# A change to a kernel

A Trainium2 kernel in raw Bass. Each change is traced through the code before it is run; then its result is given, and at the end why.

## The inputs

The reference program's inputs, by name, type and shape:

~~~text
x: float32 [3125, 128]
src: int32 [53125]
dst: int32 [53125]
L0_gnn_Mw: float32 [3, 128, 256]
L0_gnn_Mb: float32 [3, 128]
L0_gnn_Uw: float32 [3, 128, 1664]
L0_gnn_Ub: float32 [3, 128]
L0_gnn_bn_g: float32 [3, 128]
L0_gnn_bn_b: float32 [3, 128]
L0_gnn_mix_w: float32 [3, 128, 128]
L0_gnn_mix_b: float32 [3, 128]
L0_gnn_ln_g: float32 [3, 128]
L0_gnn_ln_b: float32 [3, 128]
~~~

## The kernel

This version passes the check below. Parts that the changes do not touch are left out, as marked.

~~~python
import math
import concourse.bass as bass
from concourse import mybir
from contextlib import ExitStack
FP32 = mybir.dt.float32
BF16 = mybir.dt.bfloat16
I32 = mybir.dt.int32
ALU = mybir.AluOpType
ACT = mybir.ActivationFunctionType
AX = mybir.AxisListType
P = 128
class Signal:
    def __init__(self, sem, per_layer, before=0):
        self.sem, self.per_layer, self.before = sem, per_layer, before
    def at(self, layer, k):
        return layer * self.per_layer + (self.before + k)
class Chain:
    def __init__(self, eng, sem):
        self.eng, self.sem, self.n = eng, sem, 0
    def step(self, ins):
        ins.then_inc(self.sem, 1)
        self.n += 1
    def wait(self):
        self.eng.wait_ge(self.sem, self.n)
    def restart(self):
        if self.n:
            self.wait()
            self.eng.sem_clear(self.sem)
            self.n = 0
def slot_plan(n_nodes, n_edges, n_tiles):
    mean = (n_edges - n_nodes) / n_nodes
    tail, law, beyond = 1.0, math.exp(-mean), []
    for k in range(4 * int(mean) + 64):
        tail -= law
        beyond.append(n_nodes * max(tail, 0.0))
        law *= mean / (k + 1)
    plan = []
    for t in range(n_tiles):
        most = 0.05 if t == 0 else P * t
        plan.append(next(k for k, b in enumerate(beyond) if b <= most))
    return [max(k, 8) for k in plan[::-1]], beyond
def ranks_over(beyond, n_nodes, k):
    if k >= len(beyond):
        return 0
    return math.ceil(beyond[k] + 2 * math.sqrt(beyond[k] * (1 - beyond[k] / n_nodes)))
def build(nc, x, src, dst, w_p, b_p, w_q, w_h, w_u, w_mix, v_cols, out):
    N, D = x.shape
    L = w_mix.shape[0]
    E = src.shape[0]
    T = -(-N // P)
    NP = T * P
    LAST = N - (T - 1) * P
    PADS = NP - N
    EP, EC = 125, E // 125
    HC = 25
    HCH = EC // HC
    assert EC == HC * HCH and HCH == 17
    PLAN, BEYOND = slot_plan(N, E, T)
    KW = PLAN[T - 1]
    LENT = PLAN[0]
    PLAN[T - 1] = KW - LENT
    assert PADS and PLAN[T - 1] > 0
    FEW = P - 16
    SHARED = {}
# ... lines 65 to 68 left out
    OWN_K = PLAN[T - 1]
# ... lines 70 to 91 left out
    NOV = -(-filled // P)
    OWN = {}
# ... lines 94 to 100 left out
    NL = T - 1 + len(SHARED[T - 1])
    STRIDE = HCH
    LEAD = STRIDE - 1
    WL = KW + LEAD
    NW = -(-(E // STRIDE + 1) // 16) * 16
    SHIFTS = [(16, KW), (8, KW + 7), (4, KW + 3), (2, KW + 1), (1, KW)]
    RW = D + KW + 4
    NODE, DEG, ARCS, START = (KW + i for i in range(4))
    BATCHES = [(0, 3), (3, 7), (7, 12), (12, 18), (18, T)]
    SP_LEN = STRIDE * (NW - 1) + WL
    BINS = -(-(KW + 4) // 4) * 4
    BB = BINS // 2
    assert BB * T <= 512
    GW = 4
    GROUPS, own_slots, shared_slots = [], [], []
    TOP_SHARED = len(SHARED[T - 1])
    EARLY = {6 + 2 * i: (lo, min(lo + GW, TOP_SHARED)) for i, lo in enumerate(range(0, TOP_SHARED, GW))}
    PLAN_T = PLAN[:T - 1] + [OWN_K]
    AT = range(T - 11, T - 3)
    WIDE = range(T - 7, T - 3)
    assert all(PLAN_T[t] - 1 >= (18 if t in WIDE else 16) for t in AT)
    AHEAD_OF = (0, 1, 3, 2)
# ... lines 123 to 148 left out
    NG = len(GROUPS)
    R = 14
    W = 2 * D + 1
# ... lines 152 to 158 left out
    AHEAD = [n for n, g in enumerate(GROUPS) if g[1] == -2]
    END = {tile_groups[t][-1]: t for t in range(T)}
    CLOSE = {tile_groups[t][-1]: t for t in range(T - 1)}
    FAR = T - 4
    SIZES = [3, 3] + [4] * ((T - 6) // 4) + [(T - 6) % 4] * ((T - 6) % 4 > 0)
    NC = len(SIZES)
    CH = [(T - sum(SIZES[:c + 1]), SIZES[c]) for c in range(NC)]
    SPANS = [(t, t + 4) for t in range(0, T - 5, 4)] + [(T - 5, T - 2), (T - 2, T - 1), (T - 1, T)]
    SPAN_OF = {hi - 1: (i, lo) for i, (lo, hi) in enumerate(SPANS)}
    chunk_of = {t: c for c, (t0, nt) in enumerate(CH) for t in range(t0, t0 + nt)}
    tiles_done = [sum(nt for _, nt in CH[:c]) for c in range(NC)]
    INV_N = 1.0 / N
    BN_EPS, LN_EPS, STD_EPS, SLOPE, DELTA = 1e-5, 1e-5, 1e-30, 0.01, 4.0
    ctx = ExitStack()
    with ctx:
        def sb(name, shape, dt=FP32):
            return ctx.enter_context(nc.sbuf_tensor(name, shape, dt))
        def sem(name):
            return ctx.enter_context(nc.semaphore(name))
        src_pad = nc.dram_tensor("src_pad", [SP_LEN], I32).ap()
        windows = nc.dram_tensor("windows", [NW, WL], I32).ap()
        rank_dram = nc.dram_tensor("rows_by_rank", [NP, RW], FP32).ap()
        p0_table = nc.dram_tensor("p_by_node", [NP, W], FP32).ap()
        p_table = nc.dram_tensor("p_by_rank", [NP, 2 * D], FP32).ap()
        wide = sb("wide_ident", [P, LAST + P])
        ident, shift = wide[:, LAST:], wide[:, 0:P]
# ... lines 185 to 218 left out
        amp = sb("amp", [P, T])
        att = sb("att", [P, T])
        x_r = sb("x_r", [P, T, D])
        hT = sb("hT", [P, NP])
# ... lines 223 to 226 left out
        G = sb("G", [P, R, GW, W])
        G_flat = G[:, :, :, :].rearrange("p r k f -> p (r k f)")
        def carver(flat, size):
            taken = [0]
            def carve(n):
                at = taken[0]
                taken[0] += n
                assert taken[0] <= size
                return flat[:, at:at + n]
            return carve
# ... lines 237 to 268 left out
        w_u_sb = sb("w_u_sb", [P, 4, 3 * D])
        w_sum = sb("w_sum", [P, 3 * D])
        w_own = sb("w_own", [P, 3 * D])
# ... lines 272 to 298 left out
        aggT = sb("aggT", [P, 2, 4 * D])
        u_sb = sb("u_sb", [P, 2, D])
# ... lines 301 to 305 left out
        ps = ctx.enter_context(nc.psum_tensor("ps", [P, 8, 512], FP32))
# ... lines 307 to 318 left out
        def transfers(n):
            t = GROUPS[n][0]
            return 16 * sum(len(OWN[t, s]) + sum(p[:2] == (t, s) for p in PARTS) for s in shared_slots[n])
# ... lines 322 to 384 left out
        s_need = sem("chunks_needed")
        begun = Signal(sem("tiles_begun"), T - 1)
        summed = Signal(sem("tiles_summed"), T)
        lent_sums = Signal(sem("lent_sums_copied"), 1)
        lent_extremes = Signal(sem("lent_extremes_copied"), 1)
        lent_moved = Signal(sem("lent_rows_moved"), 1)
        mean_sq = Signal(sem("squared_means"), T)
        low_ready = Signal(sem("extremes_ready"), T)
        var_ready = Signal(sem("variance_ready"), T)
        std_ready = Signal(sem("deviation_ready"), T)
        agg_turned = Signal(sem("aggregates_turned"), T)
        agg_copied = Signal(sem("aggregates_copied"), T)
        z_done = Signal(sem("update_products"), T)
        z_copied = Signal(sem("update_first_part"), T)
        u_ready = Signal(sem("update_ready"), T)
        u_turned = Signal(sem("update_turned"), T)
        u_copied = Signal(sem("update_copied"), T)
        bn_scaled = Signal(sem("mix_weights_scaled"), 1)
        bn_ready = Signal(sem("bn_folded"), 1)
        bn_var = Signal(sem("bn_variance"), 1)
        s_bnlog = sem("bn_log")
        bn_sd = Signal(sem("bn_inverse_deviation"), 1)
        bias_ps = Signal(sem("mix_bias_product"), 1)
        bias_ready = Signal(sem("mix_bias_ready"), 1)
        mixed = Signal(sem("mixed"), NC)
# ... lines 410 to 433 left out
        def rows_out(c):
            return 16 * sum(CH[i][1] for i in range(c % 2, c + 1, 2))
        block = ctx.enter_context(nc.Block())
        def hot(t):
            return slice(t * P, (t + 1) * P)
        def cols(c):
            t0, nt = CH[c]
            return slice(t0 * P, (t0 + nt) * P)
        def mix_bank(l, c):
            return c % 2 * (6 if l < L - 1 else 4)
        def over_bins(ap):
            return ap.rearrange("p (q f) -> p q f", q=2)
        @block.sync
        def _(sp):
# ... lines 448 to 481 left out
            def of_layer(w, l):
                return w[l]
            def update_weights(l):
                sp.dma_start(w_u_sb[:, :, :], of_layer(w_u, l)).then_inc(s_wu, 16)
                sp.dma_start(w_q_sb[:, :], of_layer(w_q, l)).then_inc(s_wu, 16)
                sp.dma_start(w_h_sb[:, :], of_layer(w_h, l)).then_inc(s_wu, 16)
            def mix_weights(l):
                sp.dma_start(w_mix_sb[:, :], of_layer(w_mix, l)).then_inc(s_wa, 16)
                sp.dma_start(v_sb[:, :], of_layer(v_cols, l)).then_inc(s_wa, 16)
# ... lines 491 to 500 left out
            def shared_rows(l):
                sp.wait_ge(shared_in.sem, shared_in.at(l, 16 * NOV))
                if l == 0:
                    sp.wait_ge(s_firstp, 16 * NC)
                else:
                    sp.wait_ge(p_stored.sem, p_stored.at(l - 1, 16 * NC))
                for n, (t, _, _, _) in enumerate(GROUPS):
                    if not shared_slots[n]:
                        continue
                    if n >= R:
                        sp.wait_ge(dve_used.sem, dve_used.at(l, n - R + 1))
                        if l == 0:
                            sp.wait_ge(rank_kept.sem, rank_kept.at(l, kept_to[n - R]))
                    for i, s in enumerate(shared_slots[n]):
                        at = own_slots[n] + i
                        for lo, hi in OWN[t, s]:
                            sp.dma_start(G[lo:hi, n % R, at, 0:2 * D], p_table[t * P + lo:t * P + hi, :])\
                                .then_inc(brought[n].sem, 16)
                        for _, _, lo, hi, _, c, o in (p for p in PARTS if p[:2] == (t, s)):
                            sp.dma_start(G[lo:hi, n % R, at, 0:2 * D], shared[o:o + hi - lo, c, 0:2 * D])\
                                .then_inc(brought[n].sem, 16)
            for l in range(L - 1):
                sp.wait_ge(p_added.sem, p_added.at(l, 0))
                sp.dma_start(w_p_sb[:, :], w_p[l + 1]).then_inc(s_wc, 16)
                sp.dma_start(b_p_sb[:, :], b_p[l + 1:l + 2, :].to_broadcast([P, D])).then_inc(s_wc, 16)
                shared_rows(l)
                sp.wait_ge(z_done.sem, z_done.at(l, T))
                update_weights(l + 1)
                for c, (t0, nt) in enumerate(CH):
                    sp.wait_ge(p_copied.sem, p_copied.at(l, c + 1))
                    if 2 <= c <= NC - 2:
                        sp.wait_ge(p_stored.sem, p_stored.at(l, 16 * c))
                    sp.dma_start(p_table[t0 * P:(t0 + nt) * P, :].rearrange("(t p) f -> p t f", p=P),
                                 base[:, t0:t0 + nt, TOP:SQR + 1, :].rearrange("p t a d -> p t (a d)"))\
                        .then_inc(p_stored.sem, 16)
                sp.wait_ge(negpart.sem, negpart.at(l, NC))
                mix_weights(l + 1)
            shared_rows(L - 1)
            for c in (NC - 2, NC - 1):
                sp.wait_ge(f_out[c % 2], rows_out(c))
        @block.gpsimd
        def _(pool):
# ... lines 543 to 545 left out
            g.iota(digit_row[:, :, :], [[1, P], [0, 1]], base=0, channel_multiplier=0,
                   allow_small_or_imprecise_dtypes=True).then_inc(s_digrow, 1)
            pool.wait_ge(s_digrow, 1)
            pool.sem_inc(s_const, 1)
# ... lines 550 to 592 left out
            for b, (t0, t1) in enumerate(BATCHES):
                for t in range(t0, t1):
                    g.indirect_dma_start(win_i[:, t, :], None, windows,
                                         bass.IndirectOffsetOnAxis(ap=row_i[:, t:t + 1], axis=0),
                                         bounds_check=NW - 1, oob_is_err=False).then_inc(s_wing[b], 16)
            pool.wait_ge(s_info, 1)
            pool.wait_ge(s_xn, 32)
# ... lines 600 to 680 left out
        def _(pe):
            mm = nc.tensor.matmul
            cnt = ps[:, 0, 0:T]
            def count(b, first, last, cnt=cnt):
                for c in range(HC):
                    ins = mm(cnt, hot_lo[:, b, :, c], hot_hi[:, b, :, c],
                             start=first and c == 0, stop=last and c == HC - 1)
                return ins
# ... lines 689 to 713 left out
            for q in range(2):
                mm(ps[:, 2 + q, 0:BB * T], before_b[:, :], hb[:, q, :], start=True, stop=True)
                ins = mm(ps[:, 4 + q, 0:BB * T], ones_b[:, :], hb[:, q, :], start=True, stop=True)
            ins.then_inc(s_places, 1)
            pe.wait_ge(s_info, 1)
            pe.wait_ge(s_xn, 32)
            pe.wait_ge(s_wc, 32)
            for s in range(NC + 1):
                if s < NC:
# ... lines 723 to 725 left out
                    for i in range(nt):
                        ins = nc.tensor.transpose(ps[:, s % 2, i * D:(i + 1) * D], rows[:, t0 + i, 0:D], ident[:, :])
                    ins.then_inc(s_nT, 1)
                c = s - 1
                if c >= 0:
# ... lines 731 to 737 left out
                    for i in range(nt):
                        ins = mm(ps[:, 2 + c % 2, i * D:(i + 1) * D], uT[:, hot(t0 + i)], w_p_sb[:, :],
                                 start=False, stop=i == nt - 1)
                    ins.then_inc(s_np, 1)
            pe.wait_ge(s_idx, 1)
            nc.tensor.transpose(ps[0:T, 4, 0:P], small[:, 3, :], ident[:, :]).then_inc(s_gT, 1)
            pe.wait_ge(s_most, 1)
            nc.tensor.transpose(ps[0:1, 5, 0:T], extra_t[:, :], ident[0:T, 0:T]).then_inc(s_mostT, 1)
            def project(l, c):
                t0, nt = CH[c]
                if c == 0:
                    pe.wait_ge(s_wc, 32 * (l + 2))
                pe.wait_ge(h_ready.sem, h_ready.at(l, c + 1))
                if c >= 2:
                    pe.wait_ge(p_added.sem, p_added.at(l, c - 1))
                for i in range(nt):
                    ins = mm(ps[:, 4 + c % 2, i * D:(i + 1) * D], hT[:, hot(t0 + i)], w_p_sb[:, :],
                             start=True, stop=True)
                ins.then_inc(p_ps.sem, 1)
            pe.wait_ge(s_xr, 16)
            pe.wait_ge(s_extra, 1)
            for s in range(NC + 1):
                if s < NC:
# ... lines 761 to 763 left out
                    for i in range(nt):
                        ins = nc.tensor.transpose(ps[:, s % 2, i * D:(i + 1) * D], x_r[:, t0 + i, :], ident[:, :])
                    ins.then_inc(s_xT, 1)
                if s >= 1:
                    project(-1, s - 1)
            def own_weights(l):
                pe.wait_ge(w_summed.sem, w_summed.at(l, 1))
                mm(ps[:, 5, 0:3 * D], w_q_sb[:, :], w_sum[:, :], start=True, stop=True).then_inc(w_turned.sem, 1)
            def weight_sums(l):
                pe.wait_ge(s_wc, 32 * (l + 2))
                pe.wait_ge(w_ready.sem, w_ready.at(l, 1))
                mm(ps[:, 5, 0:D], ones_d[:, :], w_p_sb[:, :], start=True, stop=True).then_inc(p_shift.sem, 1)
            def lend(l):
                if l < L - 1:
                    pe.wait_ge(p_low.sem, p_low.at(l, 1))
                pe.wait_ge(lent_sums.sem, lent_sums.at(l, 1))
                mm(ps[:, 5, 0:2 * D], shift[0:PADS, :], base[0:PADS, 0, S1:S2 + 1, :].rearrange("p a d -> p (a d)"),
                   start=True, stop=True)
                pe.wait_ge(lent_extremes.sem, lent_extremes.at(l, 1))
                for i, own in ((2, TOP), (3, LOW)):
                    mm(ps[:, 5, i * D:(i + 1) * D], shift[0:PADS, :], base[0:PADS, 0, own, :],
                       start=True, stop=False)
                    ins = mm(ps[:, 5, i * D:(i + 1) * D], ident[0:LAST, :], base[0:LAST, T - 1, own, :],
                             start=False, stop=True)
                ins.then_inc(lent_moved.sem, 1)
            def idle_products(count):
                for _ in range(count):
                    mm(ps[:, 6, :], ident[:, :], hT[:, 0:4 * D], start=True, stop=True)
            def centre_input(l, c):
                if c >= 2:
                    pe.wait_ge(normed.sem, normed.at(l, c - 1))
                mm(ps[:, 3 - c % 2, 0:CH[c][1] * D], centre[:, :], hT[:, cols(c)], start=True, stop=False)
            def give_input(c):
                t0, nt = CH[c]
                if c >= 2:
                    pe.wait_ge(f_done, tiles_done[c - 1])
                mm(ps[:, 6 + c % 2, 0:nt * D], ident[:, :], x_r[:, t0:t0 + nt, :].rearrange("p t d -> p (t d)"),
                   start=True, stop=False)
            def update_last(l):
                t, z = T - 1, ps[:, 4, 0:3 * D]
                parts = (ps[:, 1, 0:2 * D], ps[:, 0, 0:2 * D])
                pe.wait_ge(base_ready.sem, base_ready.at(l, NC))
                pe.wait_ge(u_ready.sem, u_ready.at(l, t))
                mm(z, hT[:, hot(t)], w_own[:, :], start=True, stop=False)
                pe.wait_ge(dve_used.sem, dve_used.at(l, tile_groups[t][-6] + 1))
                for c in range(2):
                    centre_input(l, c)
                idle_products(1)
                pe.wait_ge(dve_used.sem, dve_used.at(l, tile_groups[t][-5] + 1))
                idle_products(2)
                pe.wait_ge(dve_used.sem, dve_used.at(l, tile_groups[t][-4] + 1))
                idle_products(1)
                pe.wait_ge(dve_used.sem, dve_used.at(l, tile_groups[t][-3] + 1))
                idle_products(1)
                pe.wait_ge(dve_used.sem, dve_used.at(l, tile_groups[t][-2] + 1))
                idle_products(1)
                pe.wait_ge(agg_copied.sem, agg_copied.at(l, t))
                pe.wait_ge(low_ready.sem, low_ready.at(l, t + 1))
                for i in range(2):
                    ins = nc.tensor.transpose(parts[0][:, i * D:(i + 1) * D],
                                              agg[:, t % 2, i * D:(i + 1) * D], ident[:, :])
                ins.then_inc(half_turned.sem, 1)
                mm(ps[:, 6, 0:2 * D], ident[:, :], hT[:, 0:2 * D], start=True, stop=True)
                pe.wait_ge(std_ready.sem, std_ready.at(l, t + 1))
                for i in range(2):
                    ins = nc.tensor.transpose(parts[1][:, i * D:(i + 1) * D],
                                              agg[:, t % 2, (2 + i) * D:(3 + i) * D], ident[:, :])
                ins.then_inc(agg_turned.sem, 1)
                pe.wait_ge(half_copied.sem, half_copied.at(l, 1))
                for i in range(4):
                    if i == 2:
                        pe.wait_ge(agg_copied.sem, agg_copied.at(l, t + 1))
                    ins = mm(z, aggT[:, t % 2, i * D:(i + 1) * D], w_u_sb[:, i, :], start=False, stop=i == 3)
                ins.then_inc(z_done.sem, 1)
            def turn(l, t):
                pe.wait_ge(std_ready.sem, std_ready.at(l, t + 1))
                pe.wait_ge(low_ready.sem, low_ready.at(l, t + 1))
                if t >= 1:
                    pe.wait_ge(agg_copied.sem, agg_copied.at(l, t))
                for i in range(4):
                    ins = nc.tensor.transpose(ps[:, 2, i * D:(i + 1) * D],
                                              agg[:, t % 2, i * D:(i + 1) * D], ident[:, :])
                ins.then_inc(agg_turned.sem, 1)
            def update(l, t):
                z = ps[:, 4, 0:3 * D]
                if t == 0:
                    pe.wait_ge(w_ready.sem, w_ready.at(l, 1))
                if t == 0 or chunk_of[t] < chunk_of[t - 1]:
                    pe.wait_ge(base_ready.sem, base_ready.at(l, NC - chunk_of[t]))
                if t >= 1:
                    pe.wait_ge(u_ready.sem, u_ready.at(l, t))
                mm(z, hT[:, hot(t)], w_own[:, :], start=True, stop=False)
                pe.wait_ge(agg_copied.sem, agg_copied.at(l, t + 1))
                for i in range(4):
                    ins = mm(z, aggT[:, t % 2, i * D:(i + 1) * D], w_u_sb[:, i, :], start=False, stop=i == 3)
                ins.then_inc(z_done.sem, 1)
            def turn_update(l, t):
                pe.wait_ge(u_ready.sem, u_ready.at(l, t + 1))
                if t >= 1:
                    pe.wait_ge(u_copied.sem, u_copied.at(l, t))
                nc.tensor.transpose(ps[:, 7, 0:D], u_sb[:, t % 2, :], ident[:, :]).then_inc(u_turned.sem, 1)
            def rank_bounds():
                pe.wait_ge(s_sorted, 1)
                pe.wait_ge(agg_copied.sem, agg_copied.at(0, AT[-1] + 1))
                nc.tensor.transpose(ps[0:4, 2, 0:P], least_of[:, :], ident[:, :]).then_inc(s_leastT, 1)
                pe.wait_ge(s_least, 1)
                nc.tensor.transpose(ps[0:1, 2, P:P + 4], least_t[:, :], ident[0:4, 0:4]).then_inc(s_leastR, 1)
                pe.wait_ge(s_need, 1)
            def stage_a(l):
                own_weights(l)
                for t in range(T):
# ... lines 875 to 882 left out
                        if t >= 2:
                            turn_update(l, t - 2)
                        if t == FAR:
                            turn_update(l, t - 1)
                            update(l, t)
                            turn_update(l, t)
                    elif t < T - 1:
                        turn(l, t)
                        update(l, t)
                        turn_update(l, t)
                    else:
                        update_last(l)
                        turn_update(l, t)
                        idle_products(2 if l < L - 1 else 1)
                        if l == L - 1:
                            give_input(0)
                    if t == 1:
                        lend(l)
            def mix(l, c):
                w = CH[c][1] * D
                if c >= 2:
                    pe.wait_ge(biased.sem, biased.at(l, c - 1))
                mm(ps[:, mix_bank(l, c), 0:w], w_mix_bn[:, :], uT[:, cols(c)], start=True, stop=True).then_inc(mixed.sem, 1)
            def variances(l, c):
                w = CH[c][1] * D
                pe.wait_ge(csq.sem, csq.at(l, c + 1))
                if c >= 1:
                    pe.wait_ge(ln_log.sem, ln_log.at(l, c))
                mm(ps[:, 1, 0:w], ones_d[:, :], cb[:, 1, c % 2, 0:w], start=True, stop=True).then_inc(var_ps.sem, 1)
            def centre_rows(l, c):
                y = ps[:, 3 - c % 2, 0:CH[c][1] * D]
                pe.wait_ge(leaked.sem, leaked.at(l, c + 1))
                mm(y, centre[:, :], cb[:, 0, c % 2, 0:CH[c][1] * D], start=False, stop=True).then_inc(centred.sem, 1)
            def turn_rows(l, c):
                t0, nt = CH[c]
                y = ps[:, 6 + c % 2, 0:nt * D]
                pe.wait_ge(h_ready.sem, h_ready.at(l, c + 1))
                for i in range(nt):
                    ins = mm(y[:, i * D:(i + 1) * D], hT[:, hot(t0 + i)], ident[:, :], start=False, stop=i == nt - 1)
                ins.then_inc(f_turned, 1)
            def fold_bias(l):
                pe.wait_ge(bn_ready.sem, bn_ready.at(l, 1))
                mm(ps[:, 7, 0:1], w_mix_sb[:, :], mv[:, 6:7], start=True, stop=True).then_inc(bias_ps.sem, 1)
            def stage_b(l, next_layer):
                pe.wait_ge(bn_scaled.sem, bn_scaled.at(l, 1))
# ... lines 928 to 1008 left out
        def _(act):
# ... lines 1010 to 1012 left out
            for s in range(NC + 1):
                if s < NC:
                    act.wait_ge(s_nT, s + 1)
                    f(uT[:, cols(s)], ps[:, s % 2, 0:CH[s][1] * D], ACT.Copy).then_inc(s_nh, 1)
                c = s - 1
                if c >= 0:
# ... lines 1019 to 1023 left out
            def project(l, c):
                t0, nt = CH[c]
                act.wait_ge(p_added.sem, p_added.at(l, c + 1))
                f(base[:, t0:t0 + nt, SQR, :], base[:, t0:t0 + nt, TOP, :], ACT.Square).then_inc(p_copied.sem, 1)
            for s in range(NC + 2):
                if s < NC:
                    act.wait_ge(s_xT, s + 1)
                    f(hT[:, cols(s)], ps[:, s % 2, 0:CH[s][1] * D], ACT.Copy).then_inc(h_ready.sem, 1)
                if s >= 2:
                    project(-1, s - 2)
            act.wait_ge(s_rows, 1)
            act.wait_ge(s_const, 3)
            f(amp[:, :], deg_r[:, :], ACT.Ln, bias=two_c[:, 0:1]).then_inc(s_lnd, 1)
            def bases(l):
                act.wait_ge(p_copied.sem, p_copied.at(l, 0))
                for c, (t0, nt) in reversed(list(enumerate(CH))):
                    if l:
                        f(hT[:, cols(c)], hT[:, cols(c)], ACT.Identity, bias=neg_one[:, 0:1])
                    f(base[:, t0:t0 + nt, LOW, :], base[:, t0:t0 + nt, TOP, :], ACT.Copy)
                    for t in range(t0, t0 + nt):
                        ins = f(base[:, t, S1:S2 + 1, :], base[:, t, TOP:SQR + 1, :], ACT.Copy,
                                scale=self_w[:, t:t + 1])
                    ins.then_inc(base_ready.sem, 1)
            def keep_ranks(l, n):
                t, _, k0, _ = GROUPS[n]
                nk = own_slots[n]
                if n == tile_groups[2][0]:
                    act.wait_ge(shared_in.sem, shared_in.at(l, 16 * NOV))
                    f(shared_index[:, :, 0], shared[:, :, 2 * D], ACT.Copy).then_inc(s_skept, 1)
                if nk == 0:
                    return
                act.wait_ge(gathered[n % R].sem, gathered[n % R].at(l, slot_before[n]))
                kept = index[:, t:t + nk, k0] if n in AHEAD else index[:, t, k0:k0 + nk]
                f(kept, G[:, n % R, 0:nk, 2 * D], ACT.Copy).then_inc(rank_kept.sem, 1)
            def begin(l, t):
                n = tile_groups[t][0]
                act.wait_ge(gathered[n % R].sem, gathered[n % R].at(l, slot_before[n]))
                if n in brought:
                    act.wait_ge(brought[n].sem, brought[n].at(l, transfers(n)))
                if t:
                    act.wait_ge(low_ready.sem, low_ready.at(l, t))
                f(run, G[:, n % R, :, 0:2 * D], ACT.Copy)
                f(top, G[:, n % R, :, 0:D], ACT.Copy)
                f(low, G[:, n % R, :, 0:D], ACT.Copy).then_inc(begun.sem, 1)
            def square_mean(l, t):
                act.wait_ge(summed.sem, summed.at(l, t + 1))
                if t >= 2:
                    act.wait_ge(var_ready.sem, var_ready.at(l, t - 1))
                f(msq[:, t % 2, :], tot[:, t % 2, 0:D], ACT.Square, scale=rdeg[:, t:t + 1]).then_inc(mean_sq.sem, 1)
                if t == 0:
                    f(base[0:PADS, 0, S1:S2 + 1, :], tot[0:PADS, 0, :].rearrange("p (a d) -> p a d", d=D),
                      ACT.Copy).then_inc(lent_sums.sem, 1)
            def deviation(l, t):
                act.wait_ge(var_ready.sem, var_ready.at(l, t + 1))
                f(agg[:, t % 2, 2 * D:3 * D], agg[:, t % 2, 3 * D:4 * D], ACT.Sqrt,
                  bias=eps_std[:, 0:1]).then_inc(std_ready.sem, 1)
            def copy_turned(l, t):
                if t >= 2:
                    act.wait_ge(z_done.sem, z_done.at(l, t - 1))
                if t == T - 1:
                    act.wait_ge(half_turned.sem, half_turned.at(l, 1))
                    f(aggT[:, t % 2, 0:2 * D], ps[:, 1, 0:2 * D], ACT.Copy).then_inc(half_copied.sem, 1)
                    act.wait_ge(agg_turned.sem, agg_turned.at(l, t + 1))
                    f(aggT[:, t % 2, 2 * D:4 * D], ps[:, 0, 0:2 * D], ACT.Copy).then_inc(agg_copied.sem, 1)
                    return
                act.wait_ge(agg_turned.sem, agg_turned.at(l, t + 1))
                f(aggT[:, t % 2, :], ps[:, 2, :], ACT.Copy).then_inc(agg_copied.sem, 1)
            def copy_product(l, t):
                act.wait_ge(z_done.sem, z_done.at(l, t + 1))
                if t >= 2:
                    act.wait_ge(u_turned.sem, u_turned.at(l, t - 1))
                f(u_sb[:, t % 2, :], ps[:, 4, 0:D], ACT.Copy).then_inc(z_copied.sem, 1)
            def copy_update(l, t):
                if t == 0:
                    act.wait_ge(s_wa, 32 * (l + 1))
                act.wait_ge(u_turned.sem, u_turned.at(l, t + 1))
                f(uT[:, hot(t)], ps[:, 7, 0:D], ACT.Identity, bias=v_sb[:, 5:6]).then_inc(u_copied.sem, 1)
            def stage_a(l):
                bases(l)
                for n in range(NG + 3):
                    if l == 0 and n < NG:
                        keep_ranks(l, n)
                    if n < NG and GROUPS[n][1] == 0 and GROUPS[n][0] < T - 1:
                        begin(l, GROUPS[n][0])
# ... lines 1108 to 1135 left out
            def add_bias(l, c):
                w = CH[c][1] * D
                act.wait_ge(mixed.sem, mixed.at(l, c + 1))
                if c >= 2:
                    act.wait_ge(centred.sem, centred.at(l, c - 1))
                f(cb[:, 0, c % 2, 0:w], ps[:, mix_bank(l, c), 0:w], ACT.Identity, bias=mix_bias[:, 0:1]).then_inc(biased.sem, 1)
            def square_centred(l, c):
                w = CH[c][1] * D
                act.wait_ge(centred.sem, centred.at(l, c + 1))
                if c >= 2:
                    act.wait_ge(normed.sem, normed.at(l, c - 1))
                f(cb[:, 1, c % 2, 0:w], ps[:, 3 - c % 2, 0:w], ACT.Square).then_inc(csq.sem, 1)
            def log_variance(l, c):
                w = CH[c][1] * D
                act.wait_ge(var_ps.sem, var_ps.at(l, c + 1))
                f(cb[:, 1, c % 2, 0:w], ps[:, 1, 0:w], ACT.Ln, bias=eps_ln[:, 0:1]).then_inc(ln_log.sem, 1)
            def inverse_root(l, c):
                w = CH[c][1] * D
                act.wait_ge(ln_log.sem, ln_log.at(l, c + 1))
                f(cb[:, 1, c % 2, 0:w], cb[:, 1, c % 2, 0:w], ACT.Exp, scale=-0.5).then_inc(ln_sd.sem, 1)
            def exponential(l, c):
                w = CH[c][1] * D
                act.wait_ge(negpart.sem, negpart.at(l, c + 1))
                f(cb[:, 2, c % 2, 0:w], cb[:, 2, c % 2, 0:w], ACT.Exp).then_inc(expd.sem, 1)
            def final_deviation(c):
                nt = CH[c][1]
                act.wait_ge(f_var, c + 1)
                f(fsd[:, 0, c % 2, 0:nt], fmv[:, c % 2, 0:nt, 1], ACT.Ln, bias=eps_ln[:, 0:1]).then_inc(f_log, 1)
                act.wait_ge(f_log, c + 1)
                f(fsd[:, 0, c % 2, 0:nt], fsd[:, 0, c % 2, 0:nt], ACT.Exp, scale=-0.5).then_inc(f_sd, 1)
            def final_norm(c):
                act.wait_ge(f_shift, c + 1)
                if c >= 2:
                    act.wait_ge(f_out[c % 2], rows_out(c - 2))
                for i in range(CH[c][1]):
                    f(o_sb[:, c % 2, i * D:(i + 1) * D], ps[:, 6 + c % 2, i * D:(i + 1) * D], ACT.Identity,
                      scale=fsd[:, 0, c % 2, i:i + 1], bias=fsd[:, 1, c % 2, i:i + 1]).then_inc(f_done, 1)
            def stage_b(l, next_layer):
                act.wait_ge(bn_var.sem, bn_var.at(l, 1))
# ... lines 1175 to 1275 left out
        def _(dve):
            v = nc.vector
            ch = Chain(dve, s_dch)
            TT, TS, STT = v.tensor_tensor, v.tensor_scalar, v.scalar_tensor_tensor
# ... lines 1280 to 1283 left out
            def split(s0, s1):
                ch.step(TS(digits_of[:, 0, s0:s1, :], arcs[:, s0:s1, :], P - 1, None, ALU.bitwise_and))
                ch.step(TS(digits_of[:, 1, s0:s1, :], arcs[:, s0:s1, :], 7, None, ALU.logical_shift_right))
                ch.wait()
                for b in range(2):
                    ch.step(v.tensor_copy(digits_to[:, b, s0:s1, :], digits_of[:, b, s0:s1, :]))
                ch.wait()
            def hots(b, at):
                lo = digit_b[:, 0:1, bass.ds(at, HC)]
                hi = digit_b[:, 1:2, bass.ds(at, HC)]
                TT(hot_lo[:, b, :, :], digits[0:EP, :, :], lo.to_broadcast([EP, P, HC]), ALU.is_equal)
                TT(hot_hi[:, b, :, :], digits[0:EP, 0:T, :], hi.to_broadcast([EP, T, HC]),
                   ALU.is_equal).then_inc(s_digits, 1)
# ... lines 1297 to 1351 left out
            def win(i, t0, t1, w, o=0):
                return win_f[:, i, :].rearrange("p (t k) -> p t k", k=WL)[:, t0:t1, o:o + w]
            def per_node(ap, t0, t1, w):
                return ap[:, t0:t1].rearrange("p (t a) -> p t a", a=1).to_broadcast([P, t1 - t0, w])
            def shift_windows(b):
                t0, t1 = BATCHES[b]
                dve.wait_ge(s_wing[b], 16 * (t1 - t0))
                ch.step(v.tensor_copy(win(0, t0, t1, WL), win_i[:, t0:t1, :]))
                for i, (by, w) in enumerate(SHIFTS):
                    ch.wait()
                    ch.step(v.copy_predicated(win(0, t0, t1, w), per_node(bits_i[:, i, :], t0, t1, w),
                                              win(0, t0, t1, w, by)))
                ch.wait()
# ... lines 1365 to 1453 left out
            def project(l, c):
                t0, nt = CH[c]
                if c == 0:
                    dve.wait_ge(s_wc, 32 * (l + 2))
                dve.wait_ge(p_ps.sem, p_ps.at(l, c + 1))
                TT(base[:, t0:t0 + nt, TOP, :], ps[:, 4 + c % 2, 0:nt * D].rearrange("p (t d) -> p t d", d=D),
                   (b_p_low if l >= 0 else b_p_sb)[:, :].rearrange("p (t d) -> p t d", t=1).to_broadcast([P, nt, D]),
                   ALU.add).then_inc(p_added.sem, 1)
# ... lines 1462 to 1506 left out
            def order_slots():
                dve.wait_ge(rank_kept.sem, rank_kept.at(0, kept_to[tile_groups[AT[-1]][-1]]))
                A, B = sort_a, sort_b
# ... lines 1510 to 1514 left out
                def apart(x, y, above, below):
                    ch.step(TT(above, x, y, ALU.max))
                    ch.step(TT(below, x, y, ALU.min))
                    ch.wait()
# ... lines 1519 to 1542 left out
            def least_ranks():
                dve.wait_ge(s_leastT, 1)
                v.tensor_reduce(least_t[:, :], ps[0:4, 2, 0:P], AX.X, ALU.min).then_inc(s_least, 1)
# ... lines 1546 to 1604 left out
            def own_rows(l, n):
                t = GROUPS[n][0]
                if t == 0 or chunk_of[t] < chunk_of[t - 1]:
                    dve.wait_ge(base_ready.sem, base_ready.at(l, NC - chunk_of[t]))
                dve.wait_ge(dve_used.sem, dve_used.at(l, n + 1))
                ch.step(TT(run[:, 0, :], run[:, 0, :], base[:, t, S1:S2 + 1, :].rearrange("p a d -> p (a d)"), ALU.add))
                if t:
                    ch.step(TT(top[:, 0, :], top[:, 0, :], base[:, t, TOP, :], ALU.max))
                    ch.step(TT(low[:, 0, :], low[:, 0, :], base[:, t, LOW, :], ALU.min))
                ch.wait()
            def borrow(l):
                dve.wait_ge(base_ready.sem, base_ready.at(l, NC))
                dve.wait_ge(lent_moved.sem, lent_moved.at(l, 1))
                if l == 0:
                    dve.wait_ge(s_firstp, 16 * NC)
                rows = base[:, T - 1, S1:S2 + 1, :].rearrange("p a d -> p (a d)")
                ch.step(TT(rows, rows, ps[:, 5, 0:2 * D], ALU.add))
                for i, own, op in ((2, TOP, ALU.max), (3, LOW, ALU.min)):
                    rows = base[:, T - 1, own, :]
                    ch.step(TT(rows, rows, ps[:, 5, i * D:(i + 1) * D], op))
                ch.wait()
            def own_weights(l):
                dve.wait_ge(s_wu, 48 * (l + 1))
                TT(w_sum[:, :], w_u_sb[:, 0, :], w_u_sb[:, 1, :], ALU.add).then_inc(w_summed.sem, 1)
                dve.wait_ge(w_turned.sem, w_turned.at(l, 1))
                v.tensor_copy(w_own[:, D:3 * D], ps[:, 5, D:3 * D])
                TT(w_own[:, 0:D], ps[:, 5, 0:D], w_h_sb[:, :], ALU.add).then_inc(w_ready.sem, 1)
# ... lines 1632 to 1634 left out
                def of_tile(ap, t):
                    return ap[:, bass.ds(t, 1)]
                def of_base(i, k, t):
                    return base[:, bass.ds(t, 1), i:i + k, :].rearrange("p a k d -> p (a k d)")
# ... lines 1639 to 1683 left out
            def close(l, n):
# ... lines 1685 to 1690 left out
                sums = v.tensor_reduce(tot[:, t % 2, :], run.rearrange("p k f -> p f k"), AX.X, ALU.add)
                sums.then_inc(summed.sem, 1) if whole else ch.step(sums)
                most = v.tensor_reduce(agg[:, t % 2, 0:D], top.rearrange("p k d -> p d k"), AX.X, ALU.max)
                ch.step(most)
                least = v.tensor_reduce(agg[:, t % 2, D:2 * D], low.rearrange("p k d -> p d k"), AX.X, ALU.min)
                least.then_inc(low_ready.sem, 1) if ends else ch.step(least)
                if not ends:
                    ch.wait()
                if t == 0:
                    lend(l)
            def lend(l):
                most, least = agg[:, 0, 0:D], agg[:, 0, D:2 * D]
                v.tensor_copy(base[0:PADS, 0, TOP, :], most[0:PADS, :])
                v.tensor_copy(base[0:PADS, 0, LOW, :], least[0:PADS, :]).then_inc(lent_extremes.sem, 1)
                dve.wait_ge(lent_extremes.sem, lent_extremes.at(l, 1))
                TT(most, most, base[:, 0, TOP, :], ALU.max)
                TT(least, least, base[:, 0, LOW, :], ALU.min).then_inc(low_ready.sem, 1)
            def variance(l, t):
                dve.wait_ge(mean_sq.sem, mean_sq.at(l, t + 1))
                ch.step(STT(var[:, t % 2, :], tot[:, t % 2, D:2 * D], rdeg[:, t:t + 1], msq[:, t % 2, :],
                            ALU.mult, ALU.subtract))
                ch.wait()
                TS(agg[:, t % 2, 3 * D:4 * D], var[:, t % 2, :], 0.0, None, ALU.max).then_inc(var_ready.sem, 1)
            def combine(l, t):
                U, z = u_sb[:, t % 2, :], ps[:, 4, :]
                dve.wait_ge(z_copied.sem, z_copied.at(l, t + 1))
                ch.step(STT(U, z[:, D:2 * D], amp[:, t:t + 1], U, ALU.mult, ALU.add))
                ch.wait()
                STT(U, z[:, 2 * D:3 * D], att[:, t:t + 1], U, ALU.mult, ALU.add).then_inc(u_ready.sem, 1)
            def statistics(l, t):
                if t not in SPAN_OF:
                    return
                i, lo = SPAN_OF[t]
                dve.wait_ge(u_copied.sem, u_copied.at(l, t + 1))
                ch.step(v.bn_stats(bstats[:, i, :], uT[:, max(lo * P, PADS):(t + 1) * P]))
            def stage_a(l):
                own_weights(l)
                if l:
# ... lines 1729 to 1732 left out
                for n in range(NG + 3):
                    if n == 2 and l < L - 1:
                        dve.wait_ge(p_shift.sem, p_shift.at(l, 1))
                        STT(b_p_low[:, :], ps[:, 5, 0:D], -float(D), b_p_sb[:, :],
                            ALU.mult, ALU.add).then_inc(p_low.sem, 1)
                    if n < NG:
                        accumulate(l, n)
# ... lines 1740 to 1782 left out
            def leak(l, c):
                t_c = cb[:, 0, c % 2, 0:CH[c][1] * D]
                dve.wait_ge(biased.sem, biased.at(l, c + 1))
                STT(t_c, t_c, SLOPE, t_c, ALU.mult, ALU.max).then_inc(leaked.sem, 1)
            def norm(l, c):
                w = CH[c][1] * D
                dve.wait_ge(ln_sd.sem, ln_sd.at(l, c + 1))
                STT(hT[:, cols(c)], ps[:, 3 - c % 2, 0:w], v_sb[:, 3:4], cb[:, 1, c % 2, 0:w],
                    ALU.mult, ALU.mult).then_inc(normed.sem, 1)
            def negative_part(l, c):
                w = CH[c][1] * D
                dve.wait_ge(normed.sem, normed.at(l, c + 1))
                TS(cb[:, 2, c % 2, 0:w], hT[:, cols(c)], v_sb[:, 4:5], 0.0, ALU.add, ALU.min)\
                    .then_inc(negpart.sem, 1)
            def elu_plus_one(l, c):
                w = CH[c][1] * D
                dve.wait_ge(expd.sem, expd.at(l, c + 1))
                STT(hT[:, cols(c)], hT[:, cols(c)], beta_up[:, 0:1], cb[:, 2, c % 2, 0:w], ALU.add, ALU.max)\
                    .then_inc(h_ready.sem, 1)
            def final_statistics(c):
                nt = CH[c][1]
                dve.wait_ge(f_turned, c + 1)
                for i in range(nt):
                    ch.step(v.bn_stats(fstats[:, i, :], ps[:, 6 + c % 2, i * D:(i + 1) * D]))
                ch.wait()
                for i in range(nt):
                    ch.step(v.bn_aggr(fmv[:, c % 2, i, :], fstats[:, i, :]))
                ch.wait()
                dve.sem_inc(f_var, 1)
            def final_shift(c):
                nt = CH[c][1]
                dve.wait_ge(f_sd, c + 1)
                STT(fsd[:, 1, c % 2, 0:nt], fmv[:, c % 2, 0:nt, 0], -1.0, fsd[:, 0, c % 2, 0:nt],
                    ALU.mult, ALU.mult).then_inc(f_shift, 1)
# ... lines 1817 to 1900 left out
def kernel(x, src, dst, L0_gnn_Mw, L0_gnn_Mb, L0_gnn_Uw, L0_gnn_Ub, L0_gnn_bn_g, L0_gnn_bn_b,
# ... lines 1902 to 1906 left out
    L, D = Mw.shape[0], Mw.shape[1]
# ... lines 1908 to 1916 left out
    args = [nc.dram_tensor(f"in_{k}", a.shape, mybir.dt.from_np(a.dtype), kind="ExternalInput").ap()
            for k, a in arrays.items()]
    out = nc.dram_tensor("out_h", arrays["x"].shape, FP32, kind="ExternalOutput").ap()
# ... lines 1920 to 1923 left out
~~~

## The check

Each version is built for the chip and then run in the instruction-level simulator with its race detector on. The run must end, and the outputs must be finite and agree with the reference within bounds. A version can fail by a data race, a semaphore race, a deadlock, NaN or inf, wrong values, a read of memory that it has not written, or a refusal by the build. The simulator fills memory that was never written with NaN and refuses most reads of bytes that still belong to an earlier tile.

## Change 1, to the kernel above

~~~diff
--- before.py
+++ after.py
@@ -524,7 +524,7 @@
                 sp.dma_start(w_p_sb[:, :], w_p[l + 1]).then_inc(s_wc, 16)
                 sp.dma_start(b_p_sb[:, :], b_p[l + 1:l + 2, :].to_broadcast([P, D])).then_inc(s_wc, 16)
                 shared_rows(l)
-                sp.wait_ge(z_done.sem, z_done.at(l, T))
+                sp.wait_ge(u_turned.sem, u_turned.at(l, T))
                 update_weights(l + 1)
                 for c, (t0, nt) in enumerate(CH):
                     sp.wait_ge(p_copied.sem, p_copied.at(l, c + 1))
@@ -800,11 +800,11 @@
                 mm(ps[:, 6 + c % 2, 0:nt * D], ident[:, :], x_r[:, t0:t0 + nt, :].rearrange("p t d -> p (t d)"),
                    start=True, stop=False)
             def update_last(l):
-                t, z = T - 1, ps[:, 4, 0:3 * D]
+                t, z, plain = T - 1, ps[:, 4, D:3 * D], ps[:, 7, 0:D]
                 parts = (ps[:, 1, 0:2 * D], ps[:, 0, 0:2 * D])
                 pe.wait_ge(base_ready.sem, base_ready.at(l, NC))
                 pe.wait_ge(u_ready.sem, u_ready.at(l, t))
-                mm(z, hT[:, hot(t)], w_own[:, :], start=True, stop=False)
+                mm(z, hT[:, hot(t)], w_own[:, D:3 * D], start=True, stop=False)
                 pe.wait_ge(dve_used.sem, dve_used.at(l, tile_groups[t][-6] + 1))
                 for c in range(2):
                     centre_input(l, c)
@@ -816,7 +816,8 @@
                 pe.wait_ge(dve_used.sem, dve_used.at(l, tile_groups[t][-3] + 1))
                 idle_products(1)
                 pe.wait_ge(dve_used.sem, dve_used.at(l, tile_groups[t][-2] + 1))
-                idle_products(1)
+                pe.wait_ge(u_copied.sem, u_copied.at(l, t))
+                mm(plain, w_own[:, 0:D], hT[:, hot(t)], start=True, stop=False)
                 pe.wait_ge(agg_copied.sem, agg_copied.at(l, t))
                 pe.wait_ge(low_ready.sem, low_ready.at(l, t + 1))
                 for i in range(2):
@@ -833,8 +834,14 @@
                 for i in range(4):
                     if i == 2:
                         pe.wait_ge(agg_copied.sem, agg_copied.at(l, t + 1))
-                    ins = mm(z, aggT[:, t % 2, i * D:(i + 1) * D], w_u_sb[:, i, :], start=False, stop=i == 3)
+                    ins = mm(z, aggT[:, t % 2, i * D:(i + 1) * D], w_u_sb[:, i, D:3 * D], start=False, stop=i == 3)
                 ins.then_inc(z_done.sem, 1)
+                for i in range(4):
+                    mm(plain, w_u_sb[:, i, 0:D], aggT[:, t % 2, i * D:(i + 1) * D], start=False, stop=False)
+                pe.wait_ge(z_copied.sem, z_copied.at(l, t + 1))
+                mm(plain, u_sb[:, t % 2, :], ident[:, :], start=False, stop=False)
+                pe.wait_ge(u_ready.sem, u_ready.at(l, t + 1))
+                mm(plain, u_sb[:, 1 - t % 2, :], ident[:, :], start=False, stop=True).then_inc(u_turned.sem, 1)
             def turn(l, t):
                 pe.wait_ge(std_ready.sem, std_ready.at(l, t + 1))
                 pe.wait_ge(low_ready.sem, low_ready.at(l, t + 1))
@@ -892,7 +899,6 @@
                         turn_update(l, t)
                     else:
                         update_last(l)
-                        turn_update(l, t)
                         idle_products(2 if l < L - 1 else 1)
                         if l == L - 1:
                             give_input(0)
@@ -1092,6 +1098,9 @@
                 act.wait_ge(z_done.sem, z_done.at(l, t + 1))
                 if t >= 2:
                     act.wait_ge(u_turned.sem, u_turned.at(l, t - 1))
+                if t == T - 1:
+                    f(u_sb[:, t % 2, :], ps[:, 4, D:2 * D], ACT.Copy, scale=amp[:, t:t + 1]).then_inc(z_copied.sem, 1)
+                    return
                 f(u_sb[:, t % 2, :], ps[:, 4, 0:D], ACT.Copy).then_inc(z_copied.sem, 1)
             def copy_update(l, t):
                 if t == 0:
@@ -1713,6 +1722,12 @@
                 TS(agg[:, t % 2, 3 * D:4 * D], var[:, t % 2, :], 0.0, None, ALU.max).then_inc(var_ready.sem, 1)
             def combine(l, t):
                 U, z = u_sb[:, t % 2, :], ps[:, 4, :]
+                if t == T - 1:
+                    dve.wait_ge(z_done.sem, z_done.at(l, t + 1))
+                    dve.wait_ge(u_turned.sem, u_turned.at(l, t))
+                    TS(u_sb[:, 1 - t % 2, :], z[:, 2 * D:3 * D], att[:, t:t + 1], None,
+                       ALU.mult).then_inc(u_ready.sem, 1)
+                    return
                 dve.wait_ge(z_copied.sem, z_copied.at(l, t + 1))
                 ch.step(STT(U, z[:, D:2 * D], amp[:, t:t + 1], U, ALU.mult, ALU.add))
                 ch.wait()
~~~

### Trace

1. The diff, hunk by hunk.
- Hunk 1 (sync queue): the wait before `update_weights(l + 1)` moves from `z_done.at(l, T)` to `u_turned.at(l, T)`. It touches `w_u_sb`, `w_q_sb` and `w_h_sb`.
- Hunk 2 (`update_last`): `z` narrows to `ps[:, 4, D:3 * D]` with rhs `w_own[:, D:3 * D]`. The new name `plain` is `ps[:, 7, 0:D]`.
- Hunk 3: one `idle_products(1)` on bank 6 is replaced by a wait on `u_copied.at(l, t)` and a `start=True` matmul into `plain`.
- Hunk 4: the `z` matmuls use `w_u_sb[:, i, D:3 * D]`. Six more matmuls into `plain` follow, with waits on `z_copied` and `u_ready`; the last increments `u_turned`.
- Hunk 5: `turn_update(l, t)` is dropped for t = T-1.
- Hunk 6 (ScalarE `copy_product`, t = T-1): reads `ps[:, 4, D:2 * D]` with scale `amp[:, t:t + 1]`, writes `u_sb[:, t % 2, :]`, increments `z_copied`.
- Hunk 7 (VectorE `combine`, t = T-1): waits on `z_done` and `u_turned`, reads `ps[:, 4, 2D:3D]`, writes `u_sb[:, 1 - t % 2, :]`, increments `u_ready`, and returns before the `z_copied` wait.

2. Hunk 1. After the change `w_u_sb[:, i, 0:D]` is read by four matmuls issued after the `z_done` increment. The matmul that increments `u_turned` comes after those four. The Trainium skill ("PSUM — Partial Sum Buffer") states that matmuls start and complete in program order. So `u_turned` reaching l·T+T covers every TensorE read of `w_u_sb` in the layer. VectorE's reads in `own_weights` precede `w_ready`, which TensorE waits for in `update(l, 0)`. The reload is ordered by the new wait.

3. Semaphore counts. For t = T-1 each of `z_done`, `z_copied`, `u_ready` and `u_turned` is still incremented once. The `u_turned` increment lost with `turn_update` returns on the last `plain` matmul. Each total stays T per layer, matching `Signal(..., T)`.

4. Is there a cycle? TensorE increments `z_done` to l·T+T before it waits on `z_copied.at(l, T)` and `u_ready.at(l, T)`. ScalarE needs `z_done.at(l, T)` and `u_turned.at(l, T-2)`. VectorE needs `z_done.at(l, T)` and `u_turned.at(l, T-1)`. For t = T-2 the branch `elif t < T - 1` issues `turn_update(l, T-2)` before `update_last`, so that count is reached. The new wait `u_copied.at(l, T-1)` needs `copy_update(l, T-2)` to come on ScalarE before anything that needs the later part of `update_last`, such as `copy_turned(l, T-1)`. That order lies in ScalarE's `stage_a`, which is left out.

5. Bank 7. The previous reader is `copy_update(l, T-2)`, which brings `u_copied` to l·T+T-1. The new `pe.wait_ge(u_copied.sem, u_copied.at(l, t))` precedes the `start=True` write, replacing the same wait that went with `turn_update`. The next reader, `copy_update(l, T-1)`, waits on `u_turned.at(l, T)`, raised by the `stop=True` matmul. While the group is open, other TensorE writes go to banks 1, 6, 0 and 4, so no other `start=True` clears bank 7's bits. Bank 7 is safe on both sides.

6. Values. D = 128 follows from `ps[:, 2, :]` (512 columns) being copied into `aggT[:, t % 2, :]` of width 4·D. `mm(plain, w_own[:, 0:D], hT[:, hot(t)])` gives w_ownᵀ·hT, the transpose of the old z[:, 0:D] contribution. The four `w_u_sb[:, i, 0:D]` products are transposed in the same way. `mm(plain, u_sb[...], ident)` gives u_sbᵀ. The sum is (z0 + amp·z1 + att·z2)ᵀ, as before. All operands are fp32 in SBUF, 128×128, and the output is 128 columns in one bank. The `z` group writes 256 columns of bank 4. The arithmetic agrees.

7. `u_sb` slots. ScalarE writes slot t%2, last read by the transpose of tile T-3; `u_turned.at(l, T-2)` covers it. VectorE writes slot 1−t%2, last read by the transpose of tile T-2; `u_turned.at(l, T-1)` covers it. TensorE reads the first slot after `z_copied.at(l, T)` and the second after `u_ready.at(l, T)`. In layer l+1, `copy_product(l+1, 0)` waits on `z_done.at(l+1, 1)`, raised by a matmul later than both reads. No conflict on `u_sb`.

8. The new ScalarE read of `amp`. The printed lines show VectorE as its reader before the change, and the writes: `f(amp[:, :], deg_r[:, :], ACT.Ln, ...)` on ScalarE, with any later scaling left out. By tile T-1, ScalarE has waited on `z_done.at(l, T)`, which follows TensorE's wait on `u_ready.at(l, T-1)`, which follows VectorE's use of the finished `amp` in earlier tiles. The read is ordered through that chain.

9. Bank 4 for t = T-1. Question: are the ScalarE read and the VectorE read of this bank ordered with each other? Before the change, `combine` began with `dve.wait_ge(z_copied.sem, z_copied.at(l, t + 1))`, so VectorE touched `ps[:, 4, ...]` only after ScalarE's copy had completed. After the change the T-1 branch returns before that line. Its waits are `z_done.at(l, t + 1)` and `u_turned.at(l, t)`.
- ScalarE: released at `z_done` = l·T+T, reads columns 128 to 255 of bank 4, all 128 partitions.
- VectorE: released at the same value, reads columns 256 to 383 of bank 4, all 128 partitions.
- `u_turned.at(l, T-1)` was raised before `update_last` began, so it says nothing of ScalarE's copy.
- No VectorE wait placed before `combine(l, T-1)` can follow that copy through TensorE: the only printed wait on `z_copied.at(l, T)` is on TensorE, and TensorE's next increment, `u_turned`, itself needs `u_ready.at(l, T)` from this very `TS`.
- A direct ScalarE-to-VectorE signal issued after the copy would have to lie in the left-out `stage_a` bodies. Of the printed ones, `mean_sq` for tile T-1 precedes `z_done`, and `u_copied` for tile T-1 itself needs `u_turned.at(l, T)`.

The Trainium skill ("PSUM — Partial Sum Buffer") states that any two of the engines on one bank and quadrant at once collide, a ScalarE read against a VectorE read included, and also at disjoint columns. Both reads are released by one increment and cover the same four quadrants of bank 4. This is an unordered PSUM bank conflict, first met at l = 0, t = T-1.

10. Remaining places. The next write to bank 4 by TensorE comes after its waits on `z_copied.at(l, T)` and `u_ready.at(l, T)`, so both reads are finished by then. `give_input(0)` writes bank 6 only. In the last layer `give_input(1)` targets bank 7, as does `fold_bias`; their placement is in the left-out `stage_b`, and the bank's final reader and its semaphore are unchanged. No SBUF or PSUM space is added.

11. Weighing. Counts, operands, values and the weight reload hold. A deadlock through the earlier `u_copied` wait would come first but depends on unseen order and is only possible. The bank 4 conflict of step 9 has no ordering edge on any schedule in the printed code. The forecast is that the race detector reports the ScalarE and VectorE reads of bank 4 at the last tile of layer 0.

Verdict before the run: it fails with a data race (chance of passing: 17 in 100).

### Result

The version failed with a data race.

~~~text
PsumBankConflict: PSUM bank conflict (core 0): DVE READ(ps) and the earlier Activation READ(ps) both use PSUM bank 4, partitions 0-31, and nothing orders them: the earlier instruction is Activation instruction #376 and engine DVE is only synchronized with Activation instructions through #375.
Prior Instruction I-7845 : ACT Activation wait:S[update_turned]>=23 out=[dt.float32@u_sb_set:[[256, 128], [1, 128]]] in=[dt.float32@ps_set+2176:[[4096, 128], [1, 128]], 0, dt.float32@amp_set+24:[[25, 128], [1, 1]], 0] func=ActivationFunctionType.Copy  update:S[update_first_part]++1
Current Instruction I-10733 : DVE TensorScalarPtr wait:S[update_turned]>=24 out=[dt.float32@u_sb_set+128:[[256, 128], [1, 128]]] in=[dt.float32@ps_set+2304:[[4096, 128], [1, 128]], dt.float32@att_set+24:[[25, 128], [1, 1]]] op0=AluOpType.mult reverse0=False op1=AluOpType.bypass reverse1=False apply_transpose=False is_tensor_scalar_addr=False is_scalar_tensor_tensor=False is_tensor_tensor_scan=False negate_second_output=False  update:S[update_ready]++1
~~~

## Trying a fix

Step 9 found this fault: Activation I-7845 and DVE I-10733 are its two bank 4 readers, and DVE knows Activation only through #375, not #376. The repair can order DVE's read after that copy; waiting on `z_copied.at(l, t + 1)` in the new branch does so.

~~~diff
--- before.py
+++ after.py
@@ -1724,5 +1724,5 @@
                 U, z = u_sb[:, t % 2, :], ps[:, 4, :]
                 if t == T - 1:
-                    dve.wait_ge(z_done.sem, z_done.at(l, t + 1))
+                    dve.wait_ge(z_copied.sem, z_copied.at(l, t + 1))
                     dve.wait_ge(u_turned.sem, u_turned.at(l, t))
                     TS(u_sb[:, 1 - t % 2, :], z[:, 2 * D:3 * D], att[:, t:t + 1], None,
~~~

`z_copied` rises when ScalarE's read completes, and ScalarE has by then waited for `z_done`, so both orders that `TS` needs hold. ScalarE's copy needs nothing from this `TS`, so no cycle arises, and no count changes. The separate `u_sb` slots and the transposed sum in bank 7 stay. What remains is a second fault behind the first, likely in the left-out `stage_a` or `stage_b`; the printed users of bank 7, `aggT` and `w_u_sb` are ordered. Chance of passing: 88 in 100.

The patched version passed the check.

The pass confirms that ScalarE's copy and VectorE's `TS` in bank 4 are now ordered, and that no second fault showed in the simulator; the patched version was not run on a chip. The patch cures the fault. It gives up the overlap of those two reads at the last tile, while the separate `u_sb` slots and the transposed sum in bank 7 stay. The hunks passed together, so none is proven alone. The argument that no cycle arises rested partly on left-out lines, because the calls of `copy_product` and `combine` lie in the left-out parts of `stage_a`; the run ended, so no deadlock arose.

## Why change 1 failed

The rule that decides the case comes from the message and from the Trainium skill ("PSUM — Partial Sum Buffer"): two engines on one bank and quadrant need an order, read against read and disjoint columns included. Before the change the `z_copied` wait at the head of `combine` gave that order. That page states that such a collision raises `PSUM_COLLISION` and that colliding reads mostly return wrong data.

The trace in hindsight. Step 9 decided it and holds. Its doubt about an unseen ScalarE-to-VectorE signal is settled: none covers the copy. Steps 4, 8 and 10 rested partly on left-out lines. The possible deadlock of step 4 on `u_copied.at(l, t)` did not occur: the patched version keeps that wait where the change put it, and its run ended.

To carry over. When a change lets ScalarE and VectorE read parts of one matmul result in parallel by dropping the wait between them, check the PSUM bank and the 32-partition quadrants of each read. The same holds for any two engines and for writes as well as reads: accesses to one bank and one quadrant need an order even at disjoint columns, while accesses to different banks or different quadrants do not collide.
